# A change to a kernel

A Trainium2 kernel in raw Bass. Each change is traced through the code before it is run; then its result is given, and at the end why.

## The inputs

From the reference program:

~~~python
kernel_name = 'mk_gnn_preln_d4_gnn_r8_4be431'
~~~

The reference program's inputs, by name, type and shape:

~~~text
x: float32 [6250, 128]
src: int32 [106250]
dst: int32 [106250]
edge_attr_128: float32 [106250, 128]
L0_gnn_W1: float32 [128, 128]
L0_gnn_b1: float32 [128]
L0_gnn_W2: float32 [128, 128]
L0_gnn_b2: float32 [128]
L0_gnn_eps: float32 []
L1_gnn_W1: float32 [128, 128]
L1_gnn_b1: float32 [128]
L1_gnn_W2: float32 [128, 128]
L1_gnn_b2: float32 [128]
L1_gnn_gamma: float32 [128]
L1_gnn_beta: float32 [128]
L2_gnn_weight_l: float32 [128, 128]
L2_gnn_weight_r: float32 [128, 128]
L2_gnn_att: float32 [1, 4, 32]
L2_gnn_bias: float32 [128]
L3_gnn_W_gcn: float32 [128, 128]
L3_gnn_b_gcn: float32 [128]
L3_gnn_W_ln: float32 [128, 128]
~~~

## The kernel

This version passes the check below. Parts that the changes do not touch are left out, as marked.

~~~python
from contextlib import ExitStack
import concourse.bass as bass
from concourse import mybir
f32 = mybir.dt.float32
i32 = mybir.dt.int32
ALU = mybir.AluOpType
ACT = mybir.ActivationFunctionType
AX = mybir.AxisListType
P = 128
BIG = 1e30
LN_EPS = 1e-5
BN_EPS = 1e-5
# ... lines 13 to 15 left out
GT = 4
RING = 4
CB = 4
class Chain:
    def __init__(self, eng, sem):
        self.eng, self.sem, self.base, self.n = eng, sem, 0, 0
# ... lines 22 to 30 left out
    def one(self, ins):
        self.base += 1
        self.n = self.base
        ins.then_inc(self.sem, 1)
        self.eng.wait_ge(self.sem, self.n)
def build(nc, x, src, dst, edge_attr, g0_w1, g0_b1, g0_w2, g0_b2, g0_eps, g1_w1, g1_b1, g1_w2, g1_b2,
          g1_gamma, g1_beta, g2_wl, g2_wr, g2_att, g2_bias, g3_w, g3_b, g3_wln, out):
    N = x.shape[0]
    E = src.shape[0]
    ITERS = -(-E // (P * GT * RING))
    GROUPS = ITERS * RING
    T = GROUPS * GT
    NB = -(-N // P)
    CHUNKS = -(-(NB + 1) // CB)
    NBP = CHUNKS * CB
    NW = NBP * P
    CHAINS = 32
# ... lines 48 to 54 left out
    with ctx:
        def sb(name, shape, dt=f32):
            return ctx.enter_context(nc.sbuf_tensor(name, shape, dt))
        def sem(name):
            return ctx.enter_context(nc.semaphore(name))
# ... lines 60 to 66 left out
        sorted_x = dram("sorted_x", [NW, P])
        dst_line = dram("dst_line", [T * P + 2], i32)
        X = sb("X", [P, NBP, P])
        H = sb("H", [P, NBP, P])
        HT = sb("HT", [P, NW + 4])
        AD = sb("AD", [P, 2, NW + 4])
        ACC, DEG = AD[:, 0, :], AD[:, 1, :]
        SRC = sb("SRC", [P, T])
        LD = sb("LD", [P, T])
        WIN = sb("WIN", [1, T], i32)
        GWIN = sb("GWIN", [1, GROUPS], i32)
        spread = sb("spread", [1, GROUPS])
        away = sb("away", [1, T])
        EA = sb("EA", [P, RING * GT, P])
        G = sb("G", [P, RING * GT, P])
        MSG = sb("MSG", [P, 2 * GT, P])
        OH = sb("OH", [P, RING * GT, P])
        OHT = OH[:, 2 * GT:4 * GT, :]
        EL = sb("EL", [P, T, HEADS])
        IDX = sb("IDX", [P, RING * GT], i32)
        ident = sb("ident", [P, P])
        iota_row = sb("iota_row", [P, P])
        ones = sb("ones", [P, P])
        W = {n: sb("w_" + n, [P, P]) for n in ("g0_1", "g0_2", "g1_1", "g1_2", "g3", "ln_raw", "ln")}
# ... lines 91 to 97 stand in the diff
        SD, RS, NM = (sb(n, [P, NBP]) for n in ("SD", "RS", "NM"))
        consts = sb("consts", [P, 2])
        small = sb("small", [P, 8])
        carry_rows = sb("carry_rows", [1, 2 * P])
        carry = sb("carry", [1, HEADS, CHAINS + 1])
        ends = sb("ends", [1, 2], i32)
        flag = sb("flag", [1, 2], i32)
        LABEL = sb("LABEL", [P, NBP], i32)
        PS = ctx.enter_context(nc.psum_tensor("PS", [P, 8, GT * P], f32))
        S, F = HT[:, 0:SL], HT[:, SL:2 * SL]
        NEW = ACC[:, 0:SL + 1]
        KEEP = ACC[:, SL + 1:2 * SL + 2]
        assert 2 * SL + 2 <= NW + 4
        raw = G[:].bitcast(i32)
        assert TG * 2 <= RING * GT
        dst_raw, src_raw = raw[:, 0:TG, :], raw[:, TG:2 * TG, :]
        dst_f, src_f = EA[:, 0:TG, :], EA[:, TG:2 * TG, :]
        loc_f = MSG[:, 0:TG, :]
        next_raw, badly = H[:, 0:TG, :].bitcast(i32), H[:, TG:2 * TG, :]
        flat = lambda buf: buf[:].rearrange("p b f -> p (b f)")
        HITS, PROD = flat(X), flat(H)
        PLACE, NEWID, NODE = ACC[:, 0:NW], HT[:, 0:NW], DEG[:, 0:NW]
        lower = OH[:, 0, :]
        x_stage, pair, ea_stage = OH[:, 1, :], small[:, 0:2], EA[:, RING * GT - 1, :]
        sorted_in = flat(H)[:, 0:TG * P * 2].rearrange("p (g f two) -> p g f two", f=P, two=2)
        assert E % P > 1 and 2 * TG < RING * GT and 2 * TG <= NBP
        B01, B02, B11, B3, GAM, BET, E1, ATT = range(8)
        s_pre = sem("constants_ready")
        s_w = sem("weights_loaded")
# ... lines 127 to 130 left out
        s_ix = sem("edge_tables_ready")
        s_line = sem("dst_line_written")
        s_chain = sem("vector_step_done")
        s_achain = sem("scalar_step_done")
        s_x1 = sem("rows_updated")
        s_var = sem("variances_ready")
        s_rows = sem("outputs_added")
        s_rs = sem("deviations_inverted")
        s_sd = sem("deviations_ready")
        s_bsd = sem("batch_deviation_ready")
        s_bva = sem("batch_variance_ready")
        s_dsd = sem("degree_roots_ready")
        s_ln = sem("norm_scales_ready")
        s_h = sem("h_ready")
        s_tab = sem("table_written")
        s_tp = sem("h_transposed")
        s_acc0 = sem("accumulator_started")
        s_ht = sem("ht_ready")
# ... lines 149 to 158 left out
        s_add = sem("tile_added")
# ... lines 160 to 191 left out
        s_out = sem("output_written")
# ... lines 193 to 232 left out
        def chunks(eng, body):
            with eng.Fori(0, CHUNKS // 2) as j:
                body(2 * j, 0)
                body(2 * j + 1, 1)
            body(CHUNKS - 1, 0)
# ... lines 238 to 240 left out
        def nodes(buf, c):
            return buf[:, bass.ds(c * CB, CB), :]
        def wide(buf, c):
            return buf[:, bass.ds(c * (CB * P), CB * P)]
# ... lines 245 to 251 left out
        tail_slot = FULL - (ITERS - 1) * RING * GT
        def ea_before(q):
            return 16 * ITERS + (16 if q == tail_slot // GT else 0)
# ... lines 255 to 258 left out
        def _(sp):
            def edges(view, ap, n):
# ... lines 261 to 264 left out
                sp.dma_start(view[last:last + 1, full, 0:n - FULL * P], ap[FULL * P:n].unsqueeze(0)).then_inc(s_raw, 16)
            sp.wait_ge(s_pre, 1)
# ... lines 267 to 269 left out
            sp.dma_start(X[:, 0:NB - 1, :], x[0:(NB - 1) * P, :].rearrange("(b p) f -> p b f", p=P)).then_inc(s_x, 16)
            sp.dma_start(X[0:REST, NB - 1, :], x[(NB - 1) * P:N, :]).then_inc(s_x, 16)
            for name, ap in (("g0_1", g0_w1), ("g0_2", g0_w2), ("g1_1", g1_w1), ("g1_2", g1_w2), ("g3", g3_w), ("ln_raw", g3_wln)):
                sp.dma_start(W[name][:], ap).then_inc(s_w, 16)
            sp.dma_start(WLR[:, 0:P], g2_wl).then_inc(s_w, 16)
            sp.dma_start(WLR[:, P:2 * P], g2_wr).then_inc(s_w, 16)
            for c, ap in ((B01, g0_b1), (B02, g1_b2), (B11, g1_b1), (B3, g3_b), (GAM, g1_gamma), (BET, g1_beta)):
                sp.dma_start(cols[:, c:c + 1], ap.unsqueeze(1)).then_inc(s_w, 16)
# ... lines 278 to 284 stand in the diff
                        (view[0:T - whole * P, whole], ap[whole * P * P:T * P].rearrange("(p f) -> p f", f=P)))
            sp.wait_ge(s_flag, 1)
            with sp.If(disordered(sp) != 0):
                sp.wait_ge(s_sxs, 1)
                with sp.Fori(0, FULL) as t:
                    sp.wait_ge(s_sew, t * 16)
                    sp.dma_start(ea_stage, edge_attr[bass.ds(t * P, P), :]).then_inc(s_sea, 16)
# ... lines 292 to 296 left out
                sp.wait_ge(s_sxw, NBP * 16)
                sp.dma_start(X[:], sorted_x.rearrange("(b p) f -> p b f", p=P)).then_inc(s_sld, 16)
                whole = T // P
                sp.dma_start(sorted_in[:, 0:whole].rearrange("p g f two -> p g (f two)"),
                             sorted_pairs[0:whole * P * P, :].rearrange("(g p f) two -> p g (f two)", p=P, f=P)).then_inc(s_sld, 16)
                sp.dma_start(sorted_in[0:T - whole * P, whole].rearrange("p f two -> p (f two)"),
                             sorted_pairs[whole * P * P:T * P, :].rearrange("(p f) two -> p (f two)", f=P)).then_inc(s_sld, 16)
# ... lines 304 to 306 left out
            sp.dma_start(dst_line[0:1].unsqueeze(0), ends[:, 0:1]).then_inc(s_line, 16)
            sp.dma_start(dst_line[T * P + 1:T * P + 2].unsqueeze(0), ends[:, 1:2]).then_inc(s_line, 16)
            def store_table(n, count):
                view = table[n].rearrange("(b p) f -> p b f", p=P)
                def one(c, _):
                    sp.wait_ge(s_h, c + (CHUNKS * count + 1))
                    sp.dma_start(view[:, bass.ds(c * CB, CB), :], nodes(H, c)).then_inc(s_tab, 16)
                chunks(sp, one)
            store_table(0, 0)
            def load_layer0(rows_of_edges):
                ea_view = rows_of_edges[0:FULL * P, :].rearrange("(t p) f -> p t f", p=P)
                def load_ea(i, q, tiles=GT):
                    sp.wait_ge(s_msg, i * RING + (q + 1))
                    sp.dma_start(EA[:, q * GT:q * GT + tiles, :], ea_view[:, bass.ds(i * (RING * GT) + q * GT, tiles), :]).then_inc(s_ea[q], 16)
# ... lines 321 to 341 left out
            def store_lr(c, par):
                sp.wait_ge(s_lrc, c + 1)
                sp.dma_start(hl_view[:, bass.ds(c * CB, CB), :], EA[:, par * CB:(par + 1) * CB, :]).then_inc(s_lrt[par], 16)
                sp.dma_start(hr_view[:, bass.ds(c * CB, CB), :], G[:, par * CB:(par + 1) * CB, :]).then_inc(s_lrt[par], 16)
# ... lines 346 to 348 left out
            def load_windows(starts, q, grouped):
                for k in range(1 if grouped else GT):
                    sp.dma_start(EA[:, q * GT + k, :], hl_table[bass.ds(starts[q if grouped else q * GT + k], P), :]).then_inc(s_win[q], 16)
            def keep_xj(i, q):
                sp.wait_ge(s_gath[q], i * (16 * GT) + 16 * GT * (GA * ITERS + 1))
                sp.dma_start(xj_store[bass.ds(i * RING + q, 1), :, :].rearrange("a p f -> p (a f)"),
                             G[:, q * GT:(q + 1) * GT, :].rearrange("p k f -> p (k f)")).then_inc(s_xj[q], 16)
            def attention_loads(grouped):
# ... lines 357 to 359 left out
                with sp.Fori(0, ITERS - 1) as i:
# ... lines 361 to 365 left out
                for q in range(RING):
                    keep_xj(ITERS - 1, q)
            either(sp, attention_loads)
            sp.wait_ge(s_zz, GROUPS)
            def load_xj(i, q):
                sp.wait_ge(s_msg, i * RING + (GROUPS + q + 1))
                sp.dma_start(EA[:, q * GT:(q + 1) * GT, :].rearrange("p k f -> p (k f)"),
                             xj_store[bass.ds(i * RING + q, 1), :, :].rearrange("a p f -> p (a f)")).then_inc(s_ea[q], 16)
            for q in range(RING):
                sp.wait_ge(s_xj[q], 16 * ITERS)
            with sp.Fori(0, ITERS) as i:
                for q in range(RING):
                    load_xj(i, q)
            g3_view = table[3].rearrange("(b p) f -> p b f", p=P)
            def store_g3(c, par):
# ... lines 381 to 388 stand in the diff
                    sp.dma_start(out[bass.ds(b * P, n), :], G[0:n, 0, :]).then_inc(s_out, 16)
                with sp.Fori(0, NB - 1) as b:
                    put_back(b, P)
# ... lines 392 to 400 stand in the diff
            nc.gpsimd.memset(src_raw, 0)
# ... lines 402 to 419 stand in the diff
                nc.gpsimd.affine_select(out=lower, in_=ones[:], compare_op=ALU.is_gt, fill=0.0, base=0,
                                        pattern=[[1, P]], channel_multiplier=-1).then_inc(s_scon, 1)
                with pool.Fori(0, NBP) as b:
                    pool.wait_ge(s_sxs, b + 1)
                    settle(pool)
                    nc.gpsimd.indirect_dma_start(sorted_x, bass.IndirectOffsetOnAxis(IDX[:, 0:1], 0), x_stage, None).then_inc(s_sxw, 16)
                def place_pairs(t):
                    pool.wait_ge(s_sst, t + 1)
                    settle(pool)
                    nc.gpsimd.indirect_dma_start(sorted_pairs, bass.IndirectOffsetOnAxis(IDX[:, 0:1], 0), pair, None).then_inc(s_spw, 16)
                def place_rows(t):
                    pool.wait_ge(s_sea, t * 16 + 16)
                    settle(pool)
                    nc.gpsimd.indirect_dma_start(sorted_ea, bass.IndirectOffsetOnAxis(IDX[:, 0:1], 0), ea_stage, None).then_inc(s_sew, 16)
                with pool.Fori(0, FULL + 1) as t:
# ... lines 435 to 441 left out
            def gather(n, before, ready):
                for s, value in ready:
                    pool.wait_ge(s, value)
                with pool.Fori(0, ITERS) as i:
                    for q in range(RING):
# ... lines 447 to 449 left out
                        for k in range(GT):
                            slot = q * GT + k
                            nc.gpsimd.indirect_dma_start(
                                G[:, slot, :], None, table[n],
                                bass.IndirectOffsetOnAxis(IDX[:, slot:slot + 1], 0)).then_inc(s_gath[q], 16)
# ... lines 455 to 461 left out
            nc.gpsimd.memset(ACC, 0.0).then_inc(s_az, 1)
            for q in range(RING):
                pool.wait_ge(s_xj[q], 16 * ITERS)
# ... lines 465 to 474 left out
            with pool.If(disordered(pool) != 0):
                pool.wait_ge(s_us, 16)
                with pool.Fori(0, NB) as b:
                    pool.wait_ge(s_ui, b + 1)
                    pool.wait_ge(s_out, b * 16)
                    settle(pool)
                    nc.gpsimd.indirect_dma_start(G[:, 0, :], None, sorted_x, bass.IndirectOffsetOnAxis(IDX[:, 0:1], 0)).then_inc(s_ug, 16)
                pool.wait_ge(s_ug, NB * 16)
        @block.scalar
        def _(act):
            chain = Chain(act, s_achain)
            act.sem_inc(s_el, CREDIT)
            def indices(n, i, q):
                act.wait_ge(s_gath[q], i * (16 * GT) + 16 * GT * n * ITERS)
                nc.scalar.copy(IDX[:, q * GT:(q + 1) * GT], SRC[:, bass.ds(i * (RING * GT) + q * GT, GT)]).then_inc(s_idx, 1)
# ... lines 490 to 502 left out
            def norm_rows(n, before=lambda c, par: None):
# ... lines 504 to 506 left out
                def deviations(u, size):
                    act.wait_ge(s_var, u + (n * UNITS + 1))
                    nc.scalar.activation(blocks(SD, u, size), MVS[:, bass.ds(u * (2 * CB), size * CB), 1], ACT.Sqrt,
                                         bias=consts[:, 0:1]).then_inc(s_sd, 1)
                def rows_of(u, size):
                    act.wait_ge(s_ln, u + (n * UNITS + 1))
                    for k in range(size * CB):
                        at = u * (2 * CB) + k
                        last = nc.scalar.activation(
                            H[:, bass.ds(at, 1), :].rearrange("p a f -> p (a f)"),
                            X[:, bass.ds(at, 1), :].rearrange("p a f -> p (a f)"),
                            ACT.Relu, bias=NM[:, bass.ds(at, 1)], scale=RS[:, bass.ds(at, 1)])
                        if k % CB == CB - 1:
                            last.then_inc(s_h, 1)
# ... lines 521 to 525 left out
                with act.Fori(1, UNITS - 2) as u:
                    prepare(u + 1, 2)
                    deviations(u, 2)
                    rows_of(u - 1, 2)
                prepare(UNITS - 1, 1)
                deviations(UNITS - 2, 2)
                rows_of(UNITS - 3, 2)
# ... lines 533 to 548 stand in the diff
                act.wait_ge(s_msg, i * RING + (CREDIT + q + 1))
                m = MSG[:, (q % 2) * GT:(q % 2 + 1) * GT, :]
# ... lines 551 to 571 stand in the diff
                               PS[:, 4 + 2 * par:6 + 2 * par, :].rearrange("p b (s w f) -> p b w s f", s=2, w=2)[:, :, 0])
                nc.scalar.copy(G[:, par * CB:(par + 1) * CB, :].rearrange("p (b s) f -> p b s f", s=2),
                               PS[:, 4 + 2 * par:6 + 2 * par, :].rearrange("p b (s w f) -> p b w s f", s=2, w=2)[:, :, 1]).then_inc(s_lrc, 1)
            stage_lr(0, 0)
            stage_lr(1, 1)
            with act.Fori(1, CHUNKS // 2) as j:
                for par in range(2):
                    act.wait_ge(s_lrt[par], j * 32)
# ... lines 580 to 585 stand in the diff
                nc.scalar.copy(OHT[:, b * GT:(b + 1) * GT, :].rearrange("p k f -> p (k f)"), PS[:, b, :]).then_inc(s_oht, 1)
            def copy_logits(i, q):
                b = q % 2
                act.wait_ge(s_lg, i * RING + (q + 1))
                nc.scalar.copy(EL[:, bass.ds(i * (RING * GT) + q * GT, GT), :],
                               PS[:, 4 + b, 0:GT * HEADS].rearrange("p (k h) -> p k h", h=HEADS)).then_inc(s_el, 1)
            def attend(i, q):
                if q < RING - 1:
                    copy_oht(i, q + 1)
                elif not isinstance(i, int) or i < ITERS - 1:
# ... lines 596 to 598 left out
                nc.scalar.mul(MSG[:, b * GT:(b + 1) * GT, :].rearrange("p k f -> p (k f)"), PS[:, 2 + b, :], SLOPE).then_inc(s_sl, 1)
                if q > 0:
                    copy_logits(i, q - 1)
                elif not isinstance(i, int) or i > 0:
# ... lines 603 to 605 left out
            copy_logits(ITERS - 1, RING - 1)
            for n, g in enumerate(range(0, SEG, GT)):
                w = min(GT, SEG - g)
                act.wait_ge(s_sc, n + 1)
                nc.scalar.copy(S[:, g * P:(g + w) * P], PS[:, n % 2, 0:w * P]).then_inc(s_scc, 1)
# ... lines 611 to 613 left out
            def stage_g3(c, par):
                nc.scalar.copy(G[:, par * CB:(par + 1) * CB, :].rearrange("p k f -> p (k f)"), PS[:, 4 + par, :]).then_inc(s_lrc, 1)
                nc.scalar.copy(wide(ACC, c), PS[:, 6 + par, :]).then_inc(s_ht, 1)
# ... lines 617 to 628 left out
            def hidden3(c, par):
                act.wait_ge(s_dv, c + 1)
                nc.scalar.activation(MSG[:, par * GT:(par + 1) * GT, :], MSG[:, par * GT:(par + 1) * GT, :],
                                     ACT.Relu, bias=cols[:, B3:B3 + 1]).then_inc(s_z, 1)
            chunks(act, hidden3)
        @block.vector
        def _(dve):
            chain = Chain(dve, s_chain)
# ... lines 637 to 651 left out
            nc.vector.tensor_reduce(small[:, 6:7], badly.rearrange("p g f -> p (g f)"), AX.X, ALU.max).then_inc(s_bad, 1)
# ... lines 653 to 669 left out
            with dve.If(disordered(dve) != 0):
# ... lines 671 to 703 left out
                step.one(nc.vector.scalar_tensor_tensor(NEWID, NEWID, small[:, 0:1], PROD, ALU.add, ALU.add))
                step.one(nc.vector.tensor_copy(NEWID[:, N:NW], NODE[:, N:NW]))
                step.one(nc.vector.tensor_tensor(H[:], NEWID.rearrange("p (b f) -> p b f", f=P),
                                                 ident[:].unsqueeze(1).to_broadcast([P, NBP, P]), ALU.mult))
                step.one(nc.vector.tensor_reduce(SD[:], H[:], AX.X, ALU.add))
                step.one(nc.vector.tensor_copy(LABEL[:], SD[:]))
                with dve.Fori(0, NBP) as b:
                    dve.wait_ge(s_sxw, b * 16)
                    nc.vector.tensor_copy(IDX[:, 0:1], LABEL[:, bass.ds(b, 1)])
                    nc.vector.tensor_copy(x_stage.unsqueeze(1), X[:, bass.ds(b, 1), :]).then_inc(s_sxs, 1)
                dve.wait_ge(s_sxw, NBP * 16)
                with dve.Fori(0, T) as t:
                    step.at(t, 8)
                    hits(HITS, LD, t).then_inc(s_soh, 1)
                    for c in range(CHUNKS):
                        cols_c = slice(c * CB * P, (c + 1) * CB * P)
                        dve.wait_ge(s_sp, t * CHUNKS + (c + 1))
                        nc.vector.tensor_tensor(PROD[:, cols_c], PLACE[:, cols_c], PS[:, 2 * (c % 2), :], ALU.add)
                        nc.vector.tensor_tensor(PLACE[:, cols_c], PLACE[:, cols_c], PS[:, 2 * (c % 2) + 1, :], ALU.add).then_inc(s_sq, 1)
                    dve.wait_ge(s_sq, t * CHUNKS + (CHUNKS + 2))
                    step.link(nc.vector.tensor_tensor(PROD, PROD, HITS, ALU.mult))
                    step.link(nc.vector.tensor_reduce(small[:, 2:3], PROD, AX.X, ALU.add))
                    dve.wait_ge(s_spw, t * 16)
                    chosen(pair[:, 1:2], NEWID, t)
                    step.link(hits(HITS, SRC, t))
                    chosen(pair[:, 0:1], NEWID, t)
# ... lines 730 to 737 stand in the diff
                dve.wait_ge(s_sld, 16 * 3)
                nc.vector.tensor_copy(src_f, sorted_in[:, :, :, 0])
                nc.vector.tensor_copy(dst_raw, sorted_in[:, :, :, 1])
# ... lines 741 to 745 left out
            def group_windows(grouped):
                if grouped:
                    dve.wait_ge(s_awp, 1)
                    nc.vector.tensor_tensor(LD[:], LD[:], PS[:, 4:6, :].rearrange("p b f -> p (b f)")[:, 0:T], ALU.add).then_inc(s_awd, 1)
                    dve.wait_ge(s_awd, 1)
                else:
# ... lines 752 to 758 stand in the diff
            chain.one(last)
            dve.wait_ge(s_tp0, 2)
            chain.one(nc.vector.tensor_copy(W["ln"][:], PS[:, 6, 0:P]))
            nc.vector.memset(small[:, 7:8], 0.0).then_inc(s_ix, 1)
            def norm(n, layer=None):
                bank = 4 if layer == 1 else 6
                def statistics(u, size):
                    chain.at(u, 2)
                    if layer is not None:
                        for par in range(size):
                            dve.wait_ge(s_m2, 2 * u + (par + layer * CHUNKS + 1))
                            xc = nodes(X, 2 * u + par).rearrange("p b f -> p (b f)")
                            nc.vector.tensor_tensor(xc, xc, PS[:, bank + par, :], ALU.add).then_inc(s_rows, 1)
                        dve.wait_ge(s_rows, 2 * u + (size + layer * CHUNKS))
                    settle(dve)
                    for k in range(size * CB):
                        last = nc.vector.bn_stats(ST[:, k, :], X[:, bass.ds(u * (2 * CB) + k, 1), :].rearrange("p a f -> p (a f)"))
                    chain.link(last)
# ... lines 777 to 779 left out
                    chain.link(last)
                    nc.vector.tensor_copy(MVS[:, bass.ds(u * (2 * CB), size * CB), :], MV[:, 0:size * CB, :]).then_inc(s_var, 1)
                def scales(u, size):
                    done = u + (n * UNITS + 1)
                    dve.wait_ge(s_sd, done)
                    nc.vector.reciprocal(blocks(RS, u, size), blocks(SD, u, size)).then_inc(s_rs, 1)
# ... lines 786 to 798 left out
            def start0(c, par):
                dve.wait_ge(s_tp, c + 1)
                nc.vector.tensor_scalar(wide(ACC, c), PS[:, par, :], cols[:, E1:E1 + 1], None, ALU.mult).then_inc(s_acc0, 1)
# ... lines 802 to 806 left out
            def add(i, q, a, starts, grouped, degrees=False):
# ... lines 808 to 810 left out
                if grouped:
                    dve.wait_ge(s_add, first + (a * T + GT * CREDIT))
                    if degrees:
                        w = AD[:, :, bass.ds(starts[q], P)]
                        nc.vector.tensor_tensor(w, w, PS[:, 2 * b:2 * b + 2, 0:P], ALU.add).then_inc(s_add, GT)
                    else:
                        w = ACC[:, bass.ds(starts[q], P)]
                        nc.vector.tensor_tensor(w, w, PS[:, 2 * b, 0:P], ALU.add).then_inc(s_add, GT)
                    return
                for k in range(GT):
                    dve.wait_ge(s_add, first + (a * T + GT * CREDIT + k))
                    if degrees:
                        w = AD[:, :, bass.ds(starts[q * GT + k], P)]
                        nc.vector.tensor_tensor(w, w, PS[:, 2 * b:2 * b + 2, k * P:(k + 1) * P], ALU.add).then_inc(s_add, 1)
                    else:
                        w = ACC[:, bass.ds(starts[q * GT + k], P)]
                        nc.vector.tensor_tensor(w, w, PS[:, 2 * b, k * P:(k + 1) * P], ALU.add).then_inc(s_add, 1)
            def turns(produce, consume, lead=1, windows=True):
                def all_turns(grouped):
# ... lines 830 to 832 left out
                    with dve.Fori(0, ITERS - 1) as i:
# ... lines 834 to 837 left out
                    here = starts(ITERS - 1)
                    for q in range(RING):
                        if q + lead < RING:
                            produce(ITERS - 1, q + lead)
                        consume(ITERS - 1, q, here, grouped)
                if windows:
                    either(dve, all_turns)
                else:
# ... lines 846 to 851 stand in the diff
                dve.wait_ge(s_gath[q], i * (16 * GT) + 16 * GT)
                extra = 16 if q == (tail_slot // GT) and isinstance(i, int) and i == ITERS - 1 else 0
                dve.wait_ge(s_ea[q], i * 16 + (16 + extra))
                nc.vector.tensor_tensor(MSG[:, b * GT:(b + 1) * GT, :], G[:, q * GT:(q + 1) * GT, :],
                                        EA[:, q * GT:(q + 1) * GT, :], ALU.add).then_inc(s_msg, 1)
# ... lines 857 to 866 stand in the diff
            turns(produce1, lambda i, q, starts, grouped: add(i, q, A1, starts, grouped, degrees=True), 2)
            for c in range(CHUNKS):
                n0 = c * CB * P
                w = min(CB * P, N - n0)
                dve.wait_ge(s_y, c + 1)
                last = nc.vector.bn_stats(ST[:, c, :], ACC[:, n0:n0 + w])
            chain.one(last)
            chain.one(nc.vector.bn_aggr(small[:, 0:2], ST[:, 0:CHUNKS, :].rearrange("p c s -> p (c s)")))
            nc.vector.tensor_scalar(small[:, 4:5], small[:, 1:2], BN_EPS, None, ALU.add).then_inc(s_bva, 1)
            dve.wait_ge(s_bsd, 1)
            chain.one(nc.vector.reciprocal(small[:, 4:5], small[:, 4:5]))
            chain.one(nc.vector.tensor_tensor(small[:, 2:3], small[:, 4:5], cols[:, GAM:GAM + 1], ALU.mult))
# ... lines 879 to 891 stand in the diff
            def leaky(i, q, *_):
                b = q % 2
# ... lines 894 to 899 stand in the diff
            nc.vector.tensor_copy(F.rearrange("p (g h j) -> p g h j", g=SEG, h=HEADS), el_view).then_inc(s_sort, 1)
            dve.wait_ge(s_scc, -(-SEG // GT))
            resolved = [0]
            local = H[:, 0:SEG, :].rearrange("p b f -> p (b f)")
            def scan(gate, data, join, outward, backward, initial):
                turn = (lambda ap: ap[:, ::-1]) if backward else (lambda ap: ap)
                chain.one(nc.vector.tensor_tensor_scan(turn(local), turn(gate), turn(data), initial, outward, join))
                end = local[:, 0:1] if backward else local[:, SL - 1:SL]
                nc.vector.tensor_copy(small[:, 0:1], end)
                nc.vector.tensor_reduce(small[:, 1:2], gate, AX.X, ALU.min).then_inc(s_cr, 1)
# ... lines 910 to 912 left out
                chain.one(nc.vector.tensor_copy(carry_rows[:], PS[0:1, 6, 0:2 * P]))
                for h in range(HEADS):
                    data_h = carry_rows[0:1, h * CHAINS:(h + 1) * CHAINS]
                    gate_h = carry_rows[0:1, P + h * CHAINS:P + (h + 1) * CHAINS]
                    to = carry[0:1, h, 0:CHAINS] if backward else carry[0:1, h, 1:CHAINS + 1]
                    last = nc.vector.tensor_tensor_scan(turn(to), turn(gate_h), turn(data_h), initial, outward, join)
                chain.one(last)
# ... lines 920 to 922 left out
                chain.one(nc.vector.tensor_copy(small[:, 2:3], PS[:, 7, 0:1]))
# ... lines 924 to 927 left out
            finish(F, *scan(behind, S, ALU.max, ALU.add, False, -BIG))
            finish(F, *scan(ahead, F, ALU.max, ALU.add, True, -BIG))
            nc.vector.tensor_tensor(S, S, F, ALU.subtract).then_inc(s_sub, 1)
            dve.wait_ge(s_exp, 1)
            finish(F, *scan(KEEP[:, 0:SL], S, ALU.add, ALU.mult, False, 0.0))
            finish(F, *scan(ahead, F, ALU.max, ALU.add, True, -BIG))
            chain.one(nc.vector.tensor_scalar(F, F, 1e-16, None, ALU.max))
            chain.one(nc.vector.reciprocal(F, F))
# ... lines 936 to 945 left out
            turns(message_b, lambda i, q, starts, grouped: add(i, q, AB, starts, grouped), 2)
            norm(3, 2)
            def scale3(c, par):
                dve.wait_ge(s_tp, c + (3 * CHUNKS + 1))
                nc.vector.tensor_tensor(wide(HT, c), PS[:, par, :], wide(DEG, c), ALU.mult).then_inc(s_acc0, 1)
            chunks(dve, scale3)
# ... lines 952 to 958 stand in the diff
                nc.vector.tensor_tensor(MSG[:, par * GT:(par + 1) * GT, :].rearrange("p k f -> p (k f)"),
                                        wide(ACC, c), wide(DEG, c), ALU.mult).then_inc(s_dv, 1)
# ... lines 961 to 972 stand in the diff
                    dve.wait_ge(s_ug, b * 16)
                    nc.vector.tensor_copy(IDX[:, 0:1], LABEL[:, bass.ds(b, 1)]).then_inc(s_ui, 1)
# ... lines 975 to 981 stand in the diff
                    bank, off = divmod(g * P, GT * P)
                    nc.tensor.transpose(PS[:, bank, off:off + P], src_f[:, g, :], ident[:])
                    nc.tensor.transpose(PS[:, 2 + bank, off:off + P], loc_f[:, g, :], ident[:])
                    last = nc.tensor.transpose(PS[0:1, 4 + bank, off:off + P], dst_f[:, g, 0:1], ident[:])
# ... lines 986 to 988 left out
            nc.tensor.transpose(PS[0:1, 7, 0:P], small[:, 6:7], ident[:]).then_inc(s_badt, 1)
            pe.wait_ge(s_flag, 1)
            with pe.If(disordered(pe) != 0):
                for g in range(TG):
                    bank, off = divmod(g * P, GT * P)
                    last = nc.tensor.transpose(PS[:, 4 + bank, off:off + P], dst_f[:, g, :], ident[:])
                last.then_inc(s_sdst, 1)
                pe.wait_ge(s_shits, 1)
                for c in range(CHUNKS):
                    if c >= 2:
                        pe.wait_ge(s_scc2, c - 1)
                    nc.tensor.matmul(PS[:, c % 2, :], ones[:], PLACE[:, c * CB * P:(c + 1) * CB * P], start=True, stop=True).then_inc(s_scnt, 1)
                pe.wait_ge(s_scc2, CHUNKS)
                with pe.Fori(0, T) as t:
                    pe.wait_ge(s_soh, t + 1)
                    for c in range(CHUNKS):
# ... lines 1005 to 1007 left out
                        nc.tensor.matmul(PS[:, 2 * (c % 2) + 1, :], ones[:], chunk, start=True, stop=True).then_inc(s_sp, 1)
# ... lines 1009 to 1018 left out
            pe.wait_ge(s_w, 16 * 18)
            nc.tensor.transpose(PS[:, 6, 0:P], W["ln_raw"][:], ident[:]).then_inc(s_tp0, 1)
            pe.wait_ge(s_ix, 2)
            def block_of(buf, c, k):
                at = (c * CB + k) * P
                return buf[:, at:at + P]
            def transpose_h(n, taken, per):
                for c in range(CHUNKS):
                    pe.wait_ge(s_h, n * CHUNKS + c + 1)
                    if c >= 2:
                        for s, before in taken:
                            pe.wait_ge(s, before + c - 1)
                    for k in range(CB):
                        last = nc.tensor.transpose(PS[:, c % 2, k * P:(k + 1) * P], H[:, c * CB + k, :], ident[:])
                    last.then_inc(s_tp, 1)
            def aggregate(a, ready, degrees=False, rows_of=lambda q: (MSG, (q % 2) * GT)):
                def all_turns(grouped):
                    with pe.Fori(0, ITERS) as i:
                        for q in range(RING):
# ... lines 1038 to 1041 left out
                            for k in range(GT):
                                to = slice(0, P) if grouped else slice(k * P, (k + 1) * P)
                                first, final = not grouped or k == 0, not grouped or k == GT - 1
                                last = nc.tensor.matmul(PS[:, 2 * b, to], buf[:, at + k, :], OH[:, q * GT + k, :], start=first, stop=final)
                                if degrees:
                                    last = nc.tensor.matmul(PS[:, 2 * b + 1, to], ones[:], OH[:, q * GT + k, :], start=first, stop=final)
# ... lines 1048 to 1051 left out
            transpose_h(0, [(s_acc0, 0)], 1)
            pe.wait_ge(s_acc0, CHUNKS)
# ... lines 1054 to 1056 left out
            aggregate(A0, ready0)
            def perceptron_in(n, w):
                def one(c):
                    if c >= 2:
# ... lines 1061 to 1069 stand in the diff
            for c in range(CHUNKS):
                if c + 1 < CHUNKS:
                    first(c + 1)
# ... lines 1073 to 1086 stand in the diff
            aggregate(A1, ready1, True, lambda q: (G, q * GT))
            pe.wait_ge(s_add, added(2 * GROUPS - 1))
            first = perceptron_in(1, "g1_1")
            first(0)
            for c in range(CHUNKS):
# ... lines 1092 to 1096 left out
                nc.tensor.matmul(PS[:, 6 + c % 2, :], W["g1_2"][:], MSG[:, (c % 2) * GT:(c % 2 + 1) * GT, :].rearrange("p k f -> p (k f)"),
                                 start=True, stop=True).then_inc(s_yp, 1)
            for c in range(CHUNKS):
                pe.wait_ge(s_bn, c + 1)
                if c >= 2:
# ... lines 1102 to 1113 stand in the diff
                    last = nc.tensor.matmul(PS[:, 4 + 2 * (c % 2) + k // 2, (k % 2) * 2 * P:(k % 2 + 1) * 2 * P],
                                            block_of(HT, c, k), WLR[:], start=True, stop=True)
                last.then_inc(s_lrp, 1)
            pe.wait_ge(s_lrc, CHUNKS)
            def flip(i, q):
                b = q % 2
                ohs(2, i, q)
                if not (isinstance(i, int) and i * RING + q < 2):
                    pe.wait_ge(s_oht, i * RING + (q + 1 - 2))
                for k in range(GT):
                    last = nc.tensor.transpose(PS[:, b, k * P:(k + 1) * P], OH[:, b * GT + k, :], ident[:])
                last.then_inc(s_ohtp, 1)
            def sums(i, q, grouped):
# ... lines 1127 to 1130 left out
                pe.wait_ge(s_gath[q], i * (16 * GT) + 16 * GT * (GA * ITERS + 1))
                if not (isinstance(i, int) and i * RING + q < 2):
# ... lines 1133 to 1136 left out
                for k in range(GT):
                    to = PS[:, 2 + b, k * P:(k + 1) * P]
# ... lines 1139 to 1171 left out
            for n, g in enumerate(range(0, SEG, GT)):
                if n >= 2:
                    pe.wait_ge(s_scc, n - 1)
                for k in range(min(GT, SEG - g)):
                    last = nc.tensor.transpose(PS[:, n % 2, k * P:(k + 1) * P], F[:, (g + k) * P:(g + k + 1) * P], ident[:])
                last.then_inc(s_sc, 1)
            for n in range(4):
                pe.wait_ge(s_cr, n + 1)
                nc.tensor.transpose(PS[0:1, 6, 0:P], small[:, 0:1], ident[:])
                nc.tensor.transpose(PS[0:1, 6, P:2 * P], small[:, 1:2], ident[:]).then_inc(s_crt, 1)
                pe.wait_ge(s_ci, n + 1)
                nc.tensor.transpose(PS[:, 7, 0:1], carry_rows[:, 0:P], ident[0:1, 0:1]).then_inc(s_cit, 1)
            pe.wait_ge(s_al, 1)
            for n, g in enumerate(range(0, SEG, GT)):
                if n >= 2:
                    pe.wait_ge(s_alc, n - 1)
                for k in range(min(GT, SEG - g)):
                    last = nc.tensor.transpose(PS[:, n % 2, k * P:(k + 1) * P], S[:, (g + k) * P:(g + k + 1) * P], ident[:])
# ... lines 1190 to 1192 left out
                ohs(3, i, q)
                pe.wait_ge(s_msg, i * RING + (GROUPS + CREDIT + q + 1))
            aggregate(AB, ready_b, False, lambda q: (G, q * GT))
            pe.wait_ge(s_add, added(3 * GROUPS - 1))
# ... lines 1197 to 1213 stand in the diff
            def ready3(i, q):
                ohs(4, i, q)
                pe.wait_ge(s_gath[q], i * (16 * GT) + 16 * GT * (G3 * ITERS + 1))
            aggregate(A3, ready3, False, lambda q: (G, q * GT))
            for c in range(CHUNKS):
                pe.wait_ge(s_z, 2 * CHUNKS + c + 1)
                if c >= 2:
                    pe.wait_ge(s_x1, c - 1)
                for k in range(CB):
                    last = nc.tensor.matmul(PS[:, 6 + c % 2, k * P:(k + 1) * P], MSG[:, (c % 2) * GT + k, :], W["ln"][:], start=True, stop=True)
# ... lines 1224 to 1243 left out
~~~

## The check

Each version is built for the chip and then run in the instruction-level simulator with its race detector on. The run must end, and the outputs must be finite and agree with the reference within bounds. A version can fail by a data race, a semaphore race, a deadlock, NaN or inf, wrong values, a read of memory that it has not written, or a refusal by the build. The simulator fills memory that was never written with NaN and refuses most reads of bytes that still belong to an earlier tile. The race detector takes semaphore waits and drains, with what follows from them, as order. Queue order serves between TensorE's matmuls and transposes, except in the row-tile case below; on another engine it does not order a compute instruction's write after an earlier compute instruction's read, whatever the distance. It also counts as data races, when nothing orders them, two engines on one PSUM bank and 32-partition quadrant, reads included; two matmuls from different row tiles of one tiling mode into one bank and quadrant; and two Pool instructions in which different Q7 cores both read or both write the same 16 partitions, the cores being counted from each operand's start partition. A wait on an engine's compute instruction covers its earlier compute instructions. Most reads of SBUF or PSUM bytes last written under another tensor's name are refused, padding included.

## Change 1, to the kernel above

~~~diff
--- before.py
+++ after.py
@@ -91,7 +91,7 @@
         WLR = sb("w_lr", [P, 2 * P])
         att4 = sb("att4", [P, HEADS])
         cols = sb("cols", [P, 8])
-        rows = sb("rows", [1, 2, P])
+        rows = sb("rows", [P, 2, P])
         ST = sb("ST", [P, max(2 * CB, CHUNKS), 6])
         MV = sb("MV", [P, 2 * CB, 2])
         MVS = sb("MVS", [P, NBP, 2])
@@ -278,7 +278,7 @@
             sp.dma_start(cols[:, ATT:ATT + 1], g2_att.rearrange("a h f -> (h f) a")).then_inc(s_w, 16)
             sp.dma_start(cols[:, E1:E1 + 1], g0_eps.unsqueeze(0).to_broadcast([P, 1])).then_inc(s_w, 16)
             for c, ap in ((0, g0_b2), (1, g2_bias)):
-                sp.dma_start(rows[:, c, :], ap.unsqueeze(0)).then_inc(s_w, 16)
+                sp.dma_start(rows[:, c, :], ap.unsqueeze(0).to_broadcast([P, P])).then_inc(s_w, 16)
             def by_tile(view, ap):
                 whole = T // P
                 return ((view[:, 0:whole], ap[0:whole * P * P].rearrange("(g p f) -> p g f", p=P, f=P)),
@@ -381,8 +381,8 @@
                 sp.wait_ge(s_lrc, c + (CHUNKS + 1))
                 sp.dma_start(g3_view[:, bass.ds(c * CB, CB), :], G[:, par * CB:(par + 1) * CB, :]).then_inc(s_lrt[par], 16)
             chunks(sp, store_g3)
-            sp.wait_ge(s_x1, CHUNKS)
             with sp.If(disordered(sp) != 0):
+                sp.wait_ge(s_x1, CHUNKS)
                 sp.dma_start(sorted_x.rearrange("(b p) f -> p b f", p=P), X[:]).then_inc(s_us, 16)
                 def put_back(b, n):
                     sp.wait_ge(s_ug, b * 16 + 16)
@@ -392,9 +392,16 @@
                 put_back(NB - 1, REST)
                 sp.wait_ge(s_out, NB * 16)
             with sp.Else():
-                sp.dma_start(out[0:(NB - 1) * P, :].rearrange("(b p) f -> p b f", p=P), X[:, 0:NB - 1, :]).then_inc(s_out, 16)
+                whole = (NB - 1) // CB
+                out_view = out[0:(NB - 1) * P, :].rearrange("(b p) f -> p b f", p=P)
+                with sp.Fori(0, whole) as c:
+                    sp.wait_ge(s_x1, c + 1)
+                    sp.dma_start(out_view[:, bass.ds(c * CB, CB), :], nodes(X, c)).then_inc(s_out, 16)
+                sp.wait_ge(s_x1, CHUNKS)
+                if whole * CB < NB - 1:
+                    sp.dma_start(out_view[:, whole * CB:NB - 1, :], X[:, whole * CB:NB - 1, :]).then_inc(s_out, 16)
                 sp.dma_start(out[(NB - 1) * P:N, :], X[0:REST, NB - 1, :]).then_inc(s_out, 16)
-                sp.wait_ge(s_out, 32)
+                sp.wait_ge(s_out, 16 * (whole + (whole * CB < NB - 1) + 1))
         @block.gpsimd
         def _(pool):
             nc.gpsimd.memset(dst_raw, N)
@@ -402,18 +409,17 @@
             nc.gpsimd.memset(next_raw, N)
             nc.gpsimd.memset(ends[:, 0:1], -1)
             nc.gpsimd.memset(ends[:, 1:2], N + 1)
-            nc.gpsimd.memset(X[:, NB - 1:NBP, :], 0.0)
+            nc.gpsimd.memset(X[:, NB - 1:NBP, :], 0.0).then_inc(s_pre, 1)
             nc.gpsimd.memset(ones[:], 1.0)
             nc.gpsimd.memset(consts[:, 0:1], LN_EPS)
             nc.gpsimd.memset(consts[:, 1:2], 1.0)
             nc.gpsimd.memset(att4[:], 0.0)
             nc.gpsimd.iota(iota_row[:], [[1, P]], base=0, channel_multiplier=0, allow_small_or_imprecise_dtypes=True)
-            nc.gpsimd.memset(AD[:], 0.0)
-            nc.gpsimd.memset(HT[:], 0.0)
             nc.gpsimd.memset(ident[:], 0.0).then_inc(s_pre, 1)
-            pool.wait_ge(s_pre, 1)
+            pool.wait_ge(s_pre, 2)
             nc.gpsimd.affine_select(out=ident[:], in_=ident[:], compare_op=ALU.not_equal, fill=1.0, base=0,
                                     pattern=[[-1, P]], channel_multiplier=1).then_inc(s_pre, 1)
+            nc.gpsimd.memset(DEG, 0.0)
             pool.wait_ge(s_flag, 1)
             with pool.If(disordered(pool) != 0):
                 nc.gpsimd.iota(NODE, [[1, NW]], base=0, channel_multiplier=0, allow_small_or_imprecise_dtypes=True)
@@ -533,16 +539,16 @@
                 deviations(UNITS - 1, 1)
                 rows_of(UNITS - 2, 2)
                 rows_of(UNITS - 1, 1)
-            def copy_ht(n):
+            def copy_transposed(n, to, what):
                 def one(c, par):
                     act.wait_ge(s_tp, c + (n * CHUNKS + 1))
-                    nc.scalar.copy(wide(HT, c), PS[:, par, :]).then_inc(s_ht, 1)
+                    nc.scalar.copy(wide(to, c), PS[:, par, :]).then_inc(what, 1)
                 chunks(act, one)
             def hidden_chunk(n, bias, c, par):
                 act.wait_ge(s_m1, c + (n * CHUNKS + 1))
                 nc.scalar.activation(MSG[:, par * GT:(par + 1) * GT, :].rearrange("p k f -> p (k f)"), PS[:, 4 + par, :],
                                      ACT.Relu, bias=cols[:, bias:bias + 1]).then_inc(s_z, 1)
-            act.wait_ge(s_pre, 2)
+            act.wait_ge(s_pre, 3)
             norm_rows(0)
             act.wait_ge(s_ix, 2)
             def rectify(i, q):
@@ -551,21 +557,24 @@
                 nc.scalar.activation(m, m, ACT.Relu).then_inc(s_relu, 1)
             turns(G0, rectify)
             norm_rows(1, lambda c, par: hidden_chunk(0, B01, c, par))
-            copy_ht(1)
+            copy_transposed(1, ACC, s_acc0)
             turns(G1, lambda i, q: None)
             def output1(c, par):
-                hidden_chunk(1, B11, c, par)
                 act.wait_ge(s_yp, c + 1)
                 nc.scalar.activation(wide(ACC, c), PS[:, 6 + par, :], ACT.Identity, bias=cols[:, B02:B02 + 1]).then_inc(s_y, 1)
-            chunks(act, output1)
+            hidden_chunk(1, B11, 0, 0)
+            with act.Fori(0, CHUNKS // 2) as j:
+                for par in range(2):
+                    hidden_chunk(1, B11, 2 * j + (par + 1), 1 - par)
+                    output1(2 * j + par, par)
+            output1(CHUNKS - 1, 0)
             act.wait_ge(s_bva, 1)
             nc.scalar.activation(small[:, 4:5], small[:, 4:5], ACT.Sqrt).then_inc(s_bsd, 1)
-            nc.scalar.activation(DEG, DEG, ACT.Sqrt, bias=consts[:, 1:2]).then_inc(s_dsd, 1)
             act.wait_ge(s_bns, 1)
             def batch_norm(c, _):
                 nc.scalar.activation(wide(ACC, c), wide(ACC, c), ACT.Identity, bias=small[:, 3:4], scale=small[:, 2:3]).then_inc(s_bn, 1)
             norm_rows(2, batch_norm)
-            copy_ht(2)
+            copy_transposed(2, HT, s_ht)
             def stage_lr(c, par):
                 act.wait_ge(s_lrp, c + 1)
                 nc.scalar.copy(EA[:, par * CB:(par + 1) * CB, :].rearrange("p (b s) f -> p b s f", s=2),
@@ -580,6 +589,7 @@
                     stage_lr(2 * j + par, par)
             act.wait_ge(s_lrt[0], CHUNKS // 2 * 32)
             stage_lr(CHUNKS - 1, 0)
+            nc.scalar.activation(DEG, DEG, ACT.Sqrt, bias=consts[:, 1:2]).then_inc(s_dsd, 1)
             def copy_oht(i, q):
                 b = q % 2
                 act.wait_ge(s_ohtp, i * RING + (q + 1))
@@ -730,8 +740,7 @@
                     step.link(nc.vector.tensor_copy(IDX[:, 0:1], small[:, 2:3]))
                     nc.vector.memset(small[:, 3:4], 0.0).then_inc(s_sst, 1)
                 step.done(T, 8)
-                nc.vector.memset(AD[:], 0.0)
-                nc.vector.memset(HT[:], 0.0)
+                nc.vector.memset(DEG, 0.0)
                 nc.vector.memset(H[:], 0.0)
                 step.one(nc.vector.memset(X[:], 0.0))
                 nc.vector.memset(small[:, 3:4], 0.0).then_inc(s_scl, 1)
@@ -752,7 +761,7 @@
                     dve.sem_inc(s_awd, 1)
             either(dve, group_windows)
             dve.wait_ge(s_w, 16 * 18)
-            dve.wait_ge(s_pre, 2)
+            dve.wait_ge(s_pre, 3)
             chain.one(nc.vector.tensor_scalar(cols[:, E1:E1 + 1], cols[:, E1:E1 + 1], 1.0, None, ALU.add))
             for h in range(HEADS):
                 last = nc.vector.tensor_copy(att4[h * HF:(h + 1) * HF, h:h + 1], cols[h * HF:(h + 1) * HF, ATT:ATT + 1])
@@ -846,6 +855,10 @@
                     all_turns(False)
             def multiplied(i, q, a, back):
                 dve.wait_ge(s_mm, mm(i * RING + (q - back + a * GROUPS)))
+            def add_bias(n):
+                dve.wait_ge(s_h, (2 * n + 1) * CHUNKS)
+                nc.vector.tensor_tensor(X[:], X[:], rows[:, n:n + 1, :].to_broadcast([P, NBP, P]), ALU.add)
+            add_bias(0)
             def message0(i, q):
                 b = q % 2
                 multiplied(i, q, A0, 2)
@@ -857,10 +870,8 @@
                 onehot(i, q, q)
             turns(message0, lambda i, q, starts, grouped: add(i, q, A0, starts, grouped))
             norm(1, 0)
-            def start1(c, _):
-                dve.wait_ge(s_ht, c + 1)
-                nc.vector.tensor_copy(wide(ACC, c), wide(HT, c)).then_inc(s_acc0, 1)
-            chunks(dve, start1)
+            dve.wait_ge(s_h, 2 * CHUNKS)
+            nc.vector.tensor_tensor(X[:], X[:], H[:], ALU.add)
             def produce1(i, q):
                 multiplied(i, q, A1, RING)
                 onehot(i, q, q)
@@ -879,13 +890,14 @@
             chain.one(nc.vector.tensor_tensor(small[:, 5:6], small[:, 0:1], small[:, 2:3], ALU.mult))
             nc.vector.tensor_tensor(small[:, 3:4], cols[:, BET:BET + 1], small[:, 5:6], ALU.subtract).then_inc(s_bns, 1)
             norm(2, 1)
-            dve.wait_ge(s_dsd, 1)
-            chain.one(nc.vector.reciprocal(DEG, DEG))
             dve.wait_ge(s_seg, 16 * 2 * HEADS)
             new_i, keep_i = NEW.bitcast(i32), KEEP.bitcast(i32)
             chain.one(nc.vector.tensor_tensor(NEW, new_i, keep_i, ALU.not_equal))
             chain.one(nc.vector.tensor_scalar(KEEP, NEW, -1.0, 1.0, ALU.mult, ALU.add))
             chain.one(nc.vector.tensor_scalar(NEW, NEW, -BIG, None, ALU.mult))
+            add_bias(1)
+            ROOTS = -(-NW // ITERS)
+            assert ROOTS * (ITERS - 1) < NW
             def produce_a(i, q):
                 dve.wait_ge(s_ohtp, i * RING + (q + 1 - 2)) if (isinstance(i, int) and i * RING + q >= 2) or not isinstance(i, int) else None
                 onehot(i, q, q % 2)
@@ -894,6 +906,11 @@
                 dve.wait_ge(s_sl, i * RING + (q + 1))
                 m = MSG[:, b * GT:(b + 1) * GT, :].rearrange("p k f -> p (k f)")
                 nc.vector.tensor_tensor(m, m, PS[:, 2 + b, :], ALU.max).then_inc(s_lk, 1)
+                if q == 0:
+                    n = NW - ROOTS * (ITERS - 1) if isinstance(i, int) and i == ITERS - 1 else ROOTS
+                    some = DEG[:, bass.ds(i * ROOTS, n)]
+                    nc.vector.reciprocal(some, some)
+            dve.wait_ge(s_dsd, 1)
             turns(produce_a, leaky, 2, windows=False)
             el_view = EL[:].rearrange("p (j g) h -> p g h j", g=SEG)
             dve.wait_ge(s_el, GROUPS + CREDIT)
@@ -952,7 +969,7 @@
             def produce3(i, q):
                 multiplied(i, q, A3, RING)
                 onehot(i, q, q)
-            dve.wait_ge(s_ht, 3 * CHUNKS)
+            dve.wait_ge(s_ht, 2 * CHUNKS)
             turns(produce3, lambda i, q, starts, grouped: add(i, q, A3, starts, grouped), 2)
             dve.wait_ge(s_add, added(4 * GROUPS - 1))
             def times_dinv(c, par):
@@ -961,12 +978,16 @@
             links = 1
             def last_rows(c, par):
                 chain.at(c, links)
-                times_dinv(c, par)
                 dve.wait_ge(s_m2, c + (3 * CHUNKS + 1))
                 h, xr = (nodes(v, c).rearrange("p b f -> p (b f)") for v in (H, X))
                 chain.link(nc.vector.tensor_tensor(h, h, PS[:, 6 + par, :], ALU.add))
                 nc.vector.scalar_tensor_tensor(xr, h, 0.0, xr, ALU.max, ALU.add).then_inc(s_x1, 1)
-            chunks(dve, last_rows)
+            times_dinv(0, 0)
+            with dve.Fori(0, CHUNKS // 2) as j:
+                for par in range(2):
+                    times_dinv(2 * j + (par + 1), 1 - par)
+                    last_rows(2 * j + par, par)
+            last_rows(CHUNKS - 1, 0)
             chain.done(CHUNKS, links)
             with dve.If(disordered(dve) != 0):
                 with dve.Fori(0, NB) as b:
@@ -975,7 +996,7 @@
         @block.tensor
         def _(pe):
             pe.sem_inc(s_mm, CREDIT)
-            pe.wait_ge(s_pre, 2)
+            pe.wait_ge(s_pre, 3)
             pe.wait_ge(s_f, 1)
             def transpose_edges():
                 for g in range(TG):
@@ -1061,9 +1082,6 @@
                         pe.wait_ge(s_z, n * CHUNKS + c - 1)
                     nc.tensor.matmul(PS[:, 4 + c % 2, :], W[w][:], ACC[:, c * CB * P:(c + 1) * CB * P], start=True, stop=True).then_inc(s_m1, 1)
                 return one
-            def bias_rows(bank, which, stop=False):
-                nc.tensor.matmul(PS[:, bank, :].rearrange("p (k f) -> p k f", f=P), ones[0:1, :], rows[0:1, which, :].unsqueeze(1).to_broadcast([1, CB, P]),
-                                 start=True, stop=stop)
             pe.wait_ge(s_add, added(GROUPS - 1))
             first = perceptron_in(0, "g0_1")
             first(0)
@@ -1073,14 +1091,11 @@
                 pe.wait_ge(s_z, c + 1)
                 if c >= 2:
                     pe.wait_ge(s_rows, c - 1)
-                bias_rows(6 + c % 2, 0)
                 for k in range(CB):
-                    last = nc.tensor.matmul(PS[:, 6 + c % 2, k * P:(k + 1) * P], MSG[:, (c % 2) * GT + k, :], W["g0_2"][:],
-                                            start=False, stop=k == CB - 1)
+                    last = nc.tensor.matmul(PS[:, 6 + c % 2, k * P:(k + 1) * P], MSG[:, (c % 2) * GT + k, :], W["g0_2"][:], start=True, stop=True)
                 last.then_inc(s_m2, 1)
-            transpose_h(1, [(s_ht, 0)], 1)
+            transpose_h(1, [(s_acc0, CHUNKS)], 1)
             pe.wait_ge(s_acc0, 2 * CHUNKS)
-            pe.wait_ge(s_ht, CHUNKS)
             def ready1(i, q):
                 ohs(1, i, q)
                 pe.wait_ge(s_gath[q], i * (16 * GT) + 16 * GT * (G1 * ITERS + 1))
@@ -1102,12 +1117,11 @@
                     pe.wait_ge(s_rows, CHUNKS + c - 1)
                 for k in range(CB):
                     to = PS[:, 4 + c % 2, k * P:(k + 1) * P]
-                    nc.tensor.matmul(to, block_of(ACC, c, k), ident[:], start=True, stop=False)
-                    last = nc.tensor.matmul(to, block_of(HT, c, k), ident[:], start=False, stop=True)
+                    last = nc.tensor.matmul(to, block_of(ACC, c, k), ident[:], start=True, stop=True)
                 last.then_inc(s_m2, 1)
-            transpose_h(2, [(s_ht, CHUNKS)], 1)
+            transpose_h(2, [(s_ht, 0)], 1)
             for c in range(CHUNKS):
-                pe.wait_ge(s_ht, CHUNKS + c + 1)
+                pe.wait_ge(s_ht, c + 1)
                 if c >= 2:
                     pe.wait_ge(s_lrc, c - 1)
                 for k in range(CB):
@@ -1197,17 +1211,16 @@
             for c in range(CHUNKS):
                 if c >= 2:
                     pe.wait_ge(s_rows, 2 * CHUNKS + c - 1)
-                bias_rows(6 + c % 2, 1)
                 for k in range(CB):
                     to = PS[:, 6 + c % 2, k * P:(k + 1) * P]
-                    last = nc.tensor.matmul(to, block_of(ACC, c, k), ident[:], start=False, stop=k == CB - 1)
+                    last = nc.tensor.matmul(to, block_of(ACC, c, k), ident[:], start=True, stop=True)
                 last.then_inc(s_m2, 1)
             transpose_h(3, [(s_acc0, 2 * CHUNKS)], 1)
             for c in range(CHUNKS):
                 pe.wait_ge(s_acc0, 2 * CHUNKS + c + 1)
                 if c >= 2:
                     pe.wait_ge(s_lrc, CHUNKS + c - 1)
-                    pe.wait_ge(s_ht, 2 * CHUNKS + c - 1)
+                    pe.wait_ge(s_ht, CHUNKS + c - 1)
                 for k in range(CB):
                     nc.tensor.matmul(PS[:, 4 + c % 2, k * P:(k + 1) * P], block_of(HT, c, k), W["g3"][:], start=True, stop=True)
                 nc.tensor.matmul(PS[:, 6 + c % 2, :], W["g3"][:], HT[:, c * CB * P:(c + 1) * CB * P], start=True, stop=True).then_inc(s_lrp, 1)
~~~

### Trace

1. Hunks in order.
- a. `rows` grows from [1,2,P] to [P,2,P]; its DMA broadcasts the source; `s_w` count unchanged.
- b. SP: `s_x1` wait moves into both branches; output stored per chunk; final `s_out` value recomputed.
- c. Pool: X memset now increments `s_pre`; memsets of AD and HT removed; own wait becomes 2; `memset(DEG, 0.0)` added after `affine_select`, no increment.
- d. ACT: `copy_ht` becomes `copy_transposed(n, to, what)`; `s_pre` wait 3; layer 1 copies into ACC on `s_acc0`; `output1` pipelined; DEG sqrt moves after `stage_lr`.
- e. DVE disordered branch: AD and HT memsets become a DEG memset. `s_pre` wait 3.
- f. DVE: `add_bias(0)`; `start1` replaced by `X += H`; `add_bias(1)`; DEG reciprocal split into slices inside `leaky`; `s_ht` wait 2*CHUNKS; `last_rows` pipelined.
- g. PE: `s_pre` 3; `bias_rows` removed; matmuls become start=True, stop=True; HT matmul removed; `s_ht` and `s_acc0` counts shifted.

2. `s_pre`. Increments, all from Pool: X memset (1), ident memset (2), `affine_select` (3). ACT, DVE and PE wait for 3, which covers all three. SP keeps `sp.wait_ge(s_pre, 1)`, now met at the X memset. That covers `dst_raw`, `src_raw`, `next_raw`, `ends` and the X tail, which are what the SP loads overwrite or read. SP loses order after `ones`, `consts`, `att4`, `iota_row` and `ident`; no printed SP DMA touches them.

3. `memset(DEG, 0.0)` on Pool. Its neighbour `affine_select` touches ident only. On the ordered path the first access is `add(..., degrees=True)`. DVE waits there transitively on `s_gath`, a DMA completion, which is not plainly a wait on a Pool compute instruction. Lines 435 to 441, 447 to 449 and 455 to 461, where a Pool increment or `settle` might stand, are left out. In the disordered branch the next Pool instruction is `iota(NODE, ...)` with `NODE = DEG[:, 0:NW]`: a second Pool write of the same bytes, with only `pool.wait_ge(s_flag, 1)` between, and `s_flag` does not follow from the memset. Before the change `pool.wait_ge(s_pre, 1)` covered the AD memset. Both operands start at partition 0, so the same cores write the same partitions. This is a possible race, and only for disordered input.

4. Unwritten bytes after the memsets go. ACC[:, 0:NW] is written by `start0` over all chunks, HT[:, 0:NW] by `copy_transposed(2, HT, s_ht)`. The four tail columns of ACC and HT are now never zeroed. `add` reads `ds(starts[q], P)`; the tables are declared with NW rows and `load_windows` uses the same kind of start on `hl_table`, which suggests windows end at or below NW. `S`, `F`, `NEW`, `KEEP` satisfy 2*SL+2 <= NW+4 and are written before use. In the disordered branch `PLACE` and `NEWID` lose their initial zero; their first writes are in lines 671 to 703, left out.

5. Counts. `s_acc0`: `start0` gives 1..C (C = CHUNKS), ACT now gives C+1..2C, `scale3` gives 2C+1..3C. `transpose_h(1, [(s_acc0, CHUNKS)])` waits C+c-1 for c >= 2, the copy of chunk c-2 from the same bank: closed. ACT's increments follow `s_tp`, which follows PE's `wait_ge(s_acc0, CHUNKS)`. `s_ht`: layer 2 gives 1..C, `stage_g3` gives C+1..2C; PE waits c+1, then C+c-1, and DVE waits 2C. All consistent. ACT's write into ACC chunk c follows its own waits on `s_m1` for layer 0 inside `norm_rows(1, ...)`, so PE's reads of ACC are done.

6. `add_bias(0)`. It waits `s_h >= C`, so ACT's reads of X in `norm_rows(0)` are done. What orders DVE's own earlier reads? `bn_stats` reads X and is followed by `chain.link(last)`; ACT's `s_h` follows `s_ln` and `s_var`, which follow those reads. The write after read is closed. The add has no increment. The next access to X is `tensor_tensor(xc, xc, PS[...])` in `norm(1, 0)`, after `dve.wait_ge(s_m2, ...)`. `s_m2` follows PE's `wait_ge(s_add, added(GROUPS - 1))`, a later DVE instruction, which covers the add. `rows` is covered by `wait_ge(s_w, 16 * 18)`. Both SBUF inputs start at partition 0. A repeated DMA source is allowed by the Trainium skill, "DMA: Bandwidth & Descriptors".

7. `X += H`. After `s_h >= 2C` H holds layer-1 rows, the same values HT carried transposed, so the sum is unchanged. The next write of H is `rows_of` in `norm_rows(2)`, behind `s_ln` from later DVE work. `add_bias(1)` waits 3C; its later cover is `s_add` through `s_m2` as in step 6. Padding rows of X gained the bias through the matmul before as well.

8. PSUM flags. Each matmul is a single group on its own columns; start=True clears bits, not data, and nothing accumulates afterwards. The readers wait `s_m2` on the last matmul.

9. `output1` pipeline, C odd. Order: hidden(0), hidden(1), out(0), hidden(2), out(1), ..., out(C-1). PE's `first(c)` waits `s_z >= C+c-1`. hidden(2) writes MSG half 0, last read by PE's matmul for `s_yp` 1; out(0) waited `s_yp >= 1` just before. It needs `s_m1` for chunk 2, which needs hidden(0) only. PE's lines 1092 to 1096 are left out; if yp(c) waits `s_y >= c-1`, out(c-2) is already issued. No cycle shows.

10. DEG sqrt and reciprocal. ACT's sqrt covers all NW+4 columns, zeroed by the memset of step 3. DVE waits `s_dsd` before `turns`. Slices: i = 0 covers 0..ROOTS, the last covers ROOTS*(ITERS-1)..NW; disjoint and complete. They carry no increment, but `scale3` reads DEG after many chain waits on later DVE instructions. ACT's sqrt precedes `copy_oht`, and DVE's first onehot follows `s_dsd`: no cycle. `consume(ITERS - 1, ...)` passes an int, so the last slice is selected.

11. `last_rows` pipeline. `times_dinv(c+1)` writes MSG half (c+1)%2. For chunk 2 it is issued after `last_rows(0)`, which waited `s_m2` for chunk 0, so PE's read of half 0 and ACT's `hidden3(0)` are done. Chunk 1 goes first into half 1, whose earlier users precede `wait_ge(s_add, added(4 * GROUPS - 1))` or chunk 0's equal position. `chain.at(c, links)` keeps its order; line 959's wait is not printed. PE waits `s_x1 >= c-1` before reusing the bank.

12. Output. Trip c waits `s_x1 >= c+1` and reads `nodes(X, c)`; DVE writes only later chunks. All DMAs share `s_out`, but the sole wait is for the total: `whole` + remainder + tail, times 16. No intermediate value is waited on.

13. Weighing. No certain fault follows from the printed lines. The riskiest new access is the unsignalled `memset(DEG, 0.0)`, whose order before DVE's `add` rests on Pool lines left out; the printed `s_gath` waits order DVE after DMAs that Pool issued later. Next come the unzeroed ACC and HT tail and the disordered branch. The forecast is a pass, with a data race on DEG the main alternative.

Verdict before the run: it passes the check (chance of passing: 57 in 100).

### Result

The version failed with a data race.

~~~text
RaceCondition: Single-core race (core 0)
READ(AD) without proper synchronization with prior op WRITE(AD) which is Pool instruction #19, but this READ is only synchronized with Pool instructions through #18.
Prior Instruction I-984 :  PL Memset out=[dt.float32@AD_set+6660:[[13320, 128], [1, 6660]]] mode=Const constant=0 
Current Instruction I-4677 : DVE TensorTensor out=[dt.float32@AD_set:R[DVE_tmp_4680][[13320, 128], [6660, 2], [1, 128]]] in=[dt.float32@AD_set:R[DVE_tmp_4680][[13320, 128], [6660, 2], [1, 128]], dt.float32@PS_set:[[4096, 128], [512, 2], [1, 128]]] op=AluOpType.add  update:S[tile_added]+=4
~~~

## Trying a fix

Step 3 found this access. Pool instruction #19 is `nc.gpsimd.memset(DEG, 0.0)`, offset 6660 of `AD`. DVE's `add` with `degrees=True`, updating `tile_added` by 4, is the grouped form, covered only through #18, likely the `affine_select` counted by `s_pre` 3. The memset needs its own signal.

~~~diff
--- before.py
+++ after.py
@@ -420,5 +420,6 @@
             nc.gpsimd.affine_select(out=ident[:], in_=ident[:], compare_op=ALU.not_equal, fill=1.0, base=0,
                                     pattern=[[-1, P]], channel_multiplier=1).then_inc(s_pre, 1)
-            nc.gpsimd.memset(DEG, 0.0)
+            nc.gpsimd.memset(DEG, 0.0).then_inc(s_pre, 1)
+            pool.wait_ge(s_pre, 4)
             pool.wait_ge(s_flag, 1)
             with pool.If(disordered(pool) != 0):
@@ -876,4 +877,5 @@
                 multiplied(i, q, A1, RING)
                 onehot(i, q, q)
+            dve.wait_ge(s_pre, 4)
             turns(produce1, lambda i, q, starts, grouped: add(i, q, A1, starts, grouped, degrees=True), 2)
             for c in range(CHUNKS):
~~~

The memset becomes the fourth increment of `s_pre`, and DVE waits for 4 before its first degree add; the Pool wait also orders the memset before `iota(NODE, ...)`. Waits for 3 stay valid, because the fourth increment follows the third in Pool's queue. No cycle arises, since the memset needs nothing from another engine. The remaining risk is a second fault hidden so far, in the untouched tails or the disordered branch. A pass is more likely. Chance of passing: 77 in 100.

The patched version passed the check.

The run confirms that the degree add is now ordered after the clearing of DEG; it does not test either wait alone, nor show that the disordered branch ran, and the patched version was not run on a chip. The patch cures the fault. DVE's wait for 4 orders this read directly. With that wait in place Pool's own wait is extra on the ordered path, where it holds later Pool work behind the memset, and it closes step 3's second suspicion, `iota(NODE, ...)`. By the printed lines Pool's wait would also order the read by itself: the layer 1 gathers are issued after it, `ready1` waits on `s_gath` for them, and the add follows PE's matmuls.

## Why change 1 failed

The deciding rule is the check's: a wait on an engine's compute instruction covers that one and its earlier compute instructions, never a later one. In the original, `memset(AD[:], 0.0)` stood before the first `s_pre` increment, so `dve.wait_ge(s_pre, 2)` covered it.

The Trainium skill, "GPSIMD Engine Reference", agrees: the completion of a Pool instruction gates what waits on its semaphore, and it does not hold back the next Pool instruction. A whole layer runs between the two accesses, so actual harm is unsettled (not run).

The trace in hindsight. Step 3 found the fault and left it open; step 13 then let it pass: "whose order before DVE's `add` rests on Pool lines left out". That assumed an unseen cover. Step 3 had already judged `s_gath` "not plainly a wait on a Pool compute instruction". The diff showed the write leaving the cover of `s_pre` with no new semaphore. The next printed Pool compute increments are `s_scon`, disordered branch only, and `s_az`, printed after `gather` and just before the `s_xj` waits of the attention layer. The printed lines show no cover for the memset.

Step 4 is false for ACC: "never zeroed" misses `nc.gpsimd.memset(ACC, 0.0).then_inc(s_az, 1)`, which clears the tail later. Step 11 is wrong that "line 959's wait is not printed": line 959 is the printed `nc.vector.tensor_tensor(MSG[...]` of `times_dinv`, which has no wait of its own; this has no part in the failure.

The patched version leaves the early tails unzeroed and passes. It orders `iota(NODE, ...)` after the memset, so its pass does not tell whether that pair was a fault. Nothing printed shows the disordered branch running.

To carry over. When an initialising write moves past its engine's last ready increment, find the wait that covers it for the first reader on another engine. The completion of a DMA that Pool issued later, with no wait for the memset and no drain of Pool before the issue, does not cover that memset.
